# A change to a kernel

A Trainium2 kernel in raw Bass. Each change is traced through the code before it is run; then its result is given, and at the end why.

## The inputs

From the reference program:

~~~python
kernel_name = 'mk_flamingo_gated_d1_seqx_r4_157ac0'
~~~

The reference program's inputs, by name, type and shape:

~~~text
x: float32 [32, 128, 512]
ctx_2048: float32 [32, 128, 512]
g_xattn: float32 [1]
g_ffn: float32 [1]
L0_xattn_Wq: float32 [512, 512]
L0_xattn_bq: float32 [512]
L0_xattn_Wk: float32 [512, 512]
L0_xattn_bk: float32 [512]
L0_xattn_Wv: float32 [512, 512]
L0_xattn_bv: float32 [512]
L0_xattn_Wo: float32 [512, 512]
L0_xattn_bo: float32 [512]
L0_ffn_weight: float32 [512, 512]
L0_ffn_bias: float32 [512]
L0_ffn_x_tensor_scale: float32 []
~~~

## The kernel

This version passes the check below. Parts that the changes do not touch are left out, as marked.

~~~python
from contextlib import ExitStack
import concourse.bass as bass
from concourse import mybir
F32 = mybir.dt.float32
F32R = mybir.dt.float32r
BF16 = mybir.dt.bfloat16
I32 = mybir.dt.int32
ALU = mybir.AluOpType
ACT = mybir.ActivationFunctionType
AX_X = mybir.AxisListType.X
UNROLL = 4
EPS = 1e-5
EXPONENT = 0x7F800000
F8_MAX, F4_MAX = 448.0, 6.0
MASKED = -1e30
class Tile:
    def __init__(self, n, k):
        self.n, self.k = n, k
    def __sub__(self, d):
        return Tile(self.n, self.k - d)
    def __add__(self, d):
        return Tile(self.n, self.k + d)
    def done(self, each=1, ring=1):
        at = (self.k // ring + 1) * each
        return at if self.n is None else self.n * (UNROLL // ring * each) + at
    def link(self, each, j):
        return self.done(each) - (each - j)
    def index(self):
        return self.k if self.n is None else self.n * UNROLL + self.k
def build(nc, x, ctx_in, g_xattn, g_ffn, Wq, bq, Wk, bk, Wv, bv, Wo, bo, Wf, bf, x_scale, out):
    NT, P, D = x.shape
    H, HD = 16, 32
    KC = D // P
    QD = 32
    NQ = P // QD
    NPI = 4
    PAIR = 2 * H
    BLK = 16
    NB = D // BLK
    LAST = NT + 2
    LOOP0 = 6
    LOOPS = (NT - 2 - LOOP0) // UNROLL
    LOOP1 = LOOP0 + UNROLL * LOOPS
    LN, QS = 5, 8
    T0 = Tile(None, 0)
    def valid(t):
        return t.n is not None or 0 <= t.k < NT
    def wait(eng, sem, t, each=1, ring=1):
        if valid(t):
            eng.wait_ge(sem, t.done(each, ring))
    with ExitStack() as stack:
        def sb(name, shape, dt=F32):
            return stack.enter_context(nc.sbuf_tensor(name, shape, dt))
        def sem(name):
            return stack.enter_context(nc.semaphore(name))
        ident = sb("ident", [P, P])
        ident16 = sb("ident16", [P, P], BF16)
        onesR = sb("onesR", [P, P], F32R)
        maskA = sb("maskA", [P, P], BF16)
        maskB = sb("maskB", [P, D], BF16)
        WTh = [sb(f"WTh_{w}", [P, KC, D], F32R) for w in "qkvo"]
        WTl = [sb(f"WTl_{w}", [P, KC, D], F32R) for w in "qkvo"]
        WfT = sb("WfT", [P, KC, D], BF16)
        bias = [sb(f"bias_{w}", [P, D], F32R) for w in "qk"]
        bvB = sb("bvB", [P, D])
        gbo = sb("gbo", [P, D])
        gbf = sb("gbf", [P, D])
        braw = sb("braw", [P, 2, D])
        half = sb("half", [P, 1])
        g2 = sb("g2", [P, 2])
        tg = sb("tg", [P, 2])
# ... lines 72 to 79 left out
        xTh, xTl = sb("xTh", [P, D], F32R), sb("xTl", [P, D], F32R)
        cTh, cTl = sb("cTh", [P, D], F32R), sb("cTl", [P, D], F32R)
        QA = sb("QA", [P, 2, D])
        KA = sb("KA", [P, D])
        KBD = sb("KBD", [P, NQ, D])
        vN = sb("vN", [P, 2, D])
        v_dram = nc.dram_tensor("v_scratch", [2, P, D], F32, kind="Internal").ap()
        VV = sb("VV", [P, 2, D])
        sx = sb("sx", [P, D])
        pe_ = sb("probs", [P, D])
        pn = sb("probs_n", [P, D])
        PT = sb("PT", [P, D])
        PBD = sb("PBD", [P, NQ, D])
        oN = sb("oN", [P, D])
        oTh, oTl = sb("oTh", [P, D], F32R), sb("oTl", [P, D], F32R)
        x1 = sb("x1", [P, D])
        x1b = sb("x1b", [P, 2, D])
        xh2 = sb("xh2", [P, D])
        yq = sb("yq", [P, D])
# ... lines 99 to 107 left out
        ssum = sb("ssum", [P, H])
        srec = sb("srec", [P, H])
        ln1 = sb("ln1", [P, 16])
        ln2 = sb("ln2", [P, 16])
        blk = sb("blk", [P, 8, NB])
        bhi = [oTh, oTl]
        wraw = [sb("wraw0", [P, KC, D]), sb("wraw1", [P, KC, D]), KBD, PBD]
        wraw.append(wraw[0])
        wblk = braw[:, :, :].rearrange("p a (i b) -> p (a i) b", b=KC * NB)
        wf = wraw[4][:, :, :].rearrange("p a k -> p (a k)")
        wy = wraw[1][:, :, :].rearrange("p a k -> p (a k)")
        wdq = wf.bitcast(BF16)[:, 0:KC * D]
        def wb(i):
            return wblk[:, i, :]
        banks = [stack.enter_context(nc.psum_tensor(f"bank{b}", [P, D], F32)) for b in range(8)]
        b_Wo, b_cT, b_Q, b_K, b_V, b_S, b_PV, b_oT = banks
        b_xT, b_F = b_oT, b_K
        WF_BANK = [b_K, b_Wo]
        b_dT = b_cT[:, 0:D // 2].bitcast(BF16)
        W_BANK = [0, 1, 2, 3, 4, 5, 6, 0, 5, 6, 0, 5, 0, 6, 0, 6]
        def bank_free(m):
            return max([n + 1 for n in range(m) if W_BANK[n] == W_BANK[m]], default=0)
        x_in = [sem("x_in0"), sem("x_in1")]
        c_in = [sem("c_in0"), sem("c_in1")]
        v_out = [sem("v_out0"), sem("v_out1")]
        v_in = [sem("v_in0"), sem("v_in1")]
        stored = [sem("stored0"), sem("stored1")]
        small_in, bqk_in, gbo_in, bv_in, gbf_in = sem("small_in"), sem("bqk_in"), sem("gbo_in"), sem("bv_in"), sem("gbf_in")
        w_in, wz = [sem(f"w_in{i}") for i in range(5)], sem("wz")
        set_pool, set_dve, set_act, set_pe = sem("set_pool"), sem("set_dve"), sem("set_act"), sem("set_pe")
        set_hi, set_lo, wq_dve, wq_pool = sem("set_hi"), sem("set_lo"), sem("wq_dve"), sem("wq_pool")
        set_wf, kbd_zero, pbd_zero = sem("set_wf"), sem("kbd_zero"), sem("pbd_zero")
        ln1_dve, ln1_ag, ln1_pow, xhat_ok, xb_ok = sem("ln1_dve"), sem("ln1_ag"), sem("ln1_pow"), sem("xhat_ok"), sem("xb_ok")
        xT_mm, xT_hi, xT_lo = sem("xT_mm"), sem("xT_hi"), sem("xT_lo")
        cT_mm, cT_hi, cT_lo = sem("cT_mm"), sem("cT_hi"), sem("cT_lo")
        Q_mm, K_mm, V_mm = sem("Q_mm"), sem("K_mm"), sem("V_mm")
        QA_ok, KA_ok, KBD_ok, vN_ok, vraw_ok = sem("QA_ok"), sem("KA_ok"), sem("KBD_ok"), sem("vN_ok"), sem("vraw_ok")
        S_mm, max_ok, sx_ok, exp_ok = sem("S_mm"), sem("max_ok"), sem("sx_ok"), sem("exp_ok")
        sum_ok, rec_ok, pn_ok, PT_ok, PBD_ok = sem("sum_ok"), sem("rec_ok"), sem("pn_ok"), sem("PT_ok"), sem("PBD_ok")
        PV_mm, oN_ok, oT_mm, oT_hi, oT_lo = sem("PV_mm"), sem("oN_ok"), sem("oT_mm"), sem("oT_hi"), sem("oT_lo")
        Wo_mm, x1_ok, x1b_ok = sem("Wo_mm"), sem("x1_ok"), sem("x1b_ok")
        ln2_ag, ln2_std = sem("ln2_ag"), sem("ln2_std")
        ln2_dve, ln2_pow, xh2_ok, blk_ok = sem("ln2_dve"), sem("ln2_pow"), sem("xh2_ok"), sem("blk_ok")
        y_ok, ex_ok, cq_ok, sq_ok, rq_ok = sem("y_ok"), sem("ex_ok"), sem("cq_ok"), sem("sq_ok"), sem("rq_ok")
        xdq_ok, dT_mm, xdT_ok, F_mm = sem("xdq_ok"), sem("dT_mm"), sem("xdT_ok"), sem("F_mm")
        fs_ok, out_ok = sem("fs_ok"), sem("out_ok")
        def blocks(ap):
            return ap.rearrange("p (b k) -> p b k", k=BLK)
        def per_block(ap, nb=NB):
            return ap.unsqueeze(2).to_broadcast([P, nb, BLK])
        def groups(ap):
            return ap.rearrange("p (b g) -> p b g", g=PAIR)
        def per_group(ap):
            return ap.unsqueeze(2).to_broadcast([P, H, PAIR])
        def by_head(ap):
            return ap.rearrange("p (h d) -> p h d", d=HD)
        def by_token(ap):
            return ap.rearrange("p (v h) -> p h v", h=H)
        def steps(eng, step, setup=()):
            for s in range(LOOP0):
                step(Tile(None, s))
                if s < len(setup):
                    setup[s]()
            with eng.Fori(0, LOOPS) as n:
                for u in range(UNROLL):
                    step(Tile(n, LOOP0 + u))
            for s in range(LOOP1, LAST + 1):
                step(Tile(None, s))
        block = stack.enter_context(nc.Block())
        @block.sync
        def _(sp):
            def load_w(i, w):
                sp.dma_start(wraw[i][:, :, :], w.rearrange("(a p) k -> p a k", p=P)).then_inc(w_in[i], 16)
            def dram_row(t):
                return t.index() if t.n is None else sp.snap(t.index())
            def load_x(t):
                src = x[dram_row(t), :, :]
                wait(sp, xhat_ok, t - 2)
                wait(sp, xb_ok, t - 2)
                sp.dma_start(xin[:, t.k % 2, :], src).then_inc(x_in[t.k % 2], 16)
            def load_c(t):
                src = ctx_in[dram_row(t), :, :]
                wait(sp, cT_mm, t - 2)
                sp.dma_start(cin[:, t.k % 2, :], src).then_inc(c_in[t.k % 2], 16)
            def load_rows(dst, src, signal):
                sp.dma_start(dst[:, :], src.unsqueeze(0).to_broadcast([P, D])).then_inc(signal, 16)
            load_x(T0)
            load_w(0, Wq)
            load_c(T0)
            load_w(1, Wk)
            load_w(2, Wv)
            load_rows(gbo, bo, gbo_in)
            load_x(T0 + 1)
            load_rows(bvB, bv, bv_in)
            load_c(T0 + 1)
            load_w(3, Wo)
            load_rows(gbf, bf, gbf_in)
            sp.wait_ge(set_pe, KC)
            load_w(4, Wf)
            def step(s):
                if valid(s + 2):
                    load_x(s + 2)
                if valid(s):
                    wait(sp, PV_mm, s - 2)
                if valid(s + 2):
                    load_c(s + 2)
                t = s
                if valid(t):
                    slot = t.k % 2
                    wait(sp, v_in[slot], t - 2, 16, 2)
                    sp.wait_ge(vN_ok, t.done())
                    sp.dma_start(v_dram[slot], vN[:, slot, :]).then_inc(v_out[slot], 16)
                    sp.wait_ge(v_out[slot], t.done(16, 2))
                    sp.dma_start(VV[:, slot, :].rearrange("p (q d) -> p q d", d=HD),
                                 v_dram[slot].rearrange("(q m) (g d) -> (m g) q d", m=2 * NQ, g=H))\
                        .then_inc(v_in[slot], 16)
                t = s - 3
                if valid(t):
                    dst = out[dram_row(t), :, :]
                    sp.wait_ge(out_ok, t.done())
                    sp.dma_start(dst, obuf[:, t.k % 2, :]).then_inc(stored[t.k % 2], 16)
            steps(sp, step)
            for slot in range(2):
                sp.wait_ge(stored[slot], 16 * (NT // 2))
        @block.gpsimd
        def _(pool):
# ... lines 234 to 239 left out
            pool.tensor_copy(ident16[:, :], ident[:, :]).then_inc(set_pool, 1)
            def first_rsqrt(t, stats, chain, signal):
                pool.wait_ge(chain, t.link(LN, 2))
                pool.tensor_tensor(stats[:, 9:10], stats[:, 8:9], half[:, :], ALU.pow).then_inc(signal, 1)
            def residual(t):
                wait(pool, x1_ok, t - 4)
                if t.n is None and t.k == 0:
                    pool.wait_ge(set_dve, 4)
                pool.tensor_tensor(xb[:, t.k % 4, :], xin[:, t.k % 2, :], gbo[:, :], ALU.add).then_inc(xb_ok, 1)
            def wait_normalise(t):
                pool.wait_ge(ln1_dve, t.done(LN))
                wait(pool, xT_mm, t - 2)
            def normalise(t):
                pool.tensor_scalar(xhat[:, t.k % 2, :], xin[:, t.k % 2, :], ln1[:, 11:12], ln1[:, 12:13],
                                   ALU.add, ALU.mult).then_inc(xhat_ok, 1)
            def step(s):
                t = s + 1
# ... lines 257 to 261 left out
                if valid(t):
                    pool.wait_ge(sq_ok, t.done())
                    wait(pool, xdq_ok, t - 1)
                    pool.tensor_tensor(rq[:, :], sq[:, :], cq[:, :], ALU.subtract).then_inc(rq_ok, 1)
                t = s + 1
                if valid(t):
                    normalise(t)
                if s.n is None and s.k == 0:
                    pool.wait_ge(set_pe, 3 * KC)
                    pool.memset(KBD[:, :, :], 0.0).then_inc(kbd_zero, 1)
                if s.n is None and s.k == 1:
                    pool.wait_ge(wq_dve, 3)
# ... lines 274 to 276 left out
                if valid(t):
                    pool.wait_ge(rec_ok, t.done())
                    wait(pool, PT_ok, t - 1)
                    pool.tensor_tensor(groups(pn[:, :]), groups(pe_[:, :]), per_group(srec[:, :]),
                                       ALU.mult).then_inc(pn_ok, 1)
                t = s - 2
                if valid(t):
                    first_rsqrt(t, ln2, ln2_dve, ln2_pow)
                    wait(pool, out_ok, t - 2)
                    if t.n is None and t.k == 0:
                        pool.wait_ge(set_dve, 5)
                    pool.tensor_tensor(x1b[:, t.k % 2, :], x1[:, :], gbf[:, :], ALU.add).then_inc(x1b_ok, 1)
                t = s
                if valid(t):
                    pool.wait_ge(vraw_ok, t.done())
                    if t.n is None and t.k == 0:
                        pool.wait_ge(bv_in, 16)
                    pool.tensor_tensor(vN[:, t.k % 2, :], vN[:, t.k % 2, :], bvB[:, :], ALU.add).then_inc(vN_ok, 1)
                t = s - 3
                if valid(t):
                    pool.wait_ge(fs_ok, t.done())
                    wait(pool, stored[t.k % 2], t - 2, 16, 2)
                    pool.tensor_tensor(obuf[:, t.k % 2, :], fs[:, :], x1b[:, t.k % 2, :], ALU.add)\
                        .then_inc(out_ok, 1)
                t = s - 2
                if valid(t):
                    pool.wait_ge(blk_ok, t.done(QS))
                    wait(pool, sq_ok, t - 1)
                    pool.tensor_tensor(blocks(yq[:, :]), blocks(xh2[:, :]), per_block(blk[:, 7, :]),
                                       ALU.mult).then_inc(y_ok, 1)
            def behind_step0():
                pool.wait_ge(set_pe, 4 * KC)
                pool.memset(PBD[:, :, :], 0.0).then_inc(pbd_zero, 1)
                pool.wait_ge(wq_dve, 2)
                pool.partition_all_reduce(wst[:, 1:2], wst[:, 0:1], P, bass.bass_isa.ReduceOp.max)\
                    .then_inc(wq_pool, 1)
# ... lines 313 to 316 left out
            steps(pool, step, [behind_step0])
        @block.scalar
        def _(act):
            for b, src in enumerate((bq, bk)):
                act.dma_start(braw[0:QD + 1:QD, b, :], src.unsqueeze(0).to_broadcast([2, D])).then_inc(bqk_in, 16)
            for dst, src in ((g2[:, 0:1], g_xattn), (g2[:, 1:2], g_ffn)):
                act.dma_start(dst, src.unsqueeze(0).to_broadcast([P, 1])).then_inc(small_in, 16)
            act.dma_start(ts[:, :], x_scale.to_broadcast([P, 1])).then_inc(small_in, 16)
            def high(i):
                for k in range(KC):
                    m = KC * i + k
                    act.wait_ge(set_pe, m + 1)
                    act.activation(WTh[i][:, k, :], banks[W_BANK[m]][:, :], ACT.Copy).then_inc(set_hi, 1)
            def high_x(t):
                act.wait_ge(xT_mm, t.done())
                wait(act, Q_mm, t - 1)
                act.activation(xTh[:, :], b_xT[:, :], ACT.Copy).then_inc(xT_hi, 1)
            def high_ctx(t):
                act.wait_ge(cT_mm, t.done())
                wait(act, V_mm, t - 1)
                act.activation(cTh[:, :], b_cT[:, :], ACT.Copy).then_inc(cT_hi, 1)
            def weight_f():
                for part, bank in enumerate(WF_BANK):
                    act.wait_ge(set_pe, 4 * KC + part + 1)
                    act.activation(WfT[:, 2 * part:2 * part + 2, :].rearrange("p a n -> p (a n)"),
                                   bank[:, :].bitcast(BF16), ACT.Copy).then_inc(set_wf, 1)
            def step(s):
                t = s - 2
                if valid(t):
                    act.wait_ge(oT_mm, t.done())
                    wait(act, Wo_mm, t - 1)
                    act.activation(oTh[:, :], b_oT[:, :], ACT.Copy).then_inc(oT_hi, 1)
                t = s - 1
                if valid(t):
                    act.wait_ge(sx_ok, t.done())
                    wait(act, pn_ok, t - 1)
                    act.activation(pe_[:, :], sx[:, :], ACT.Exp).then_inc(exp_ok, 1)
                t = s
                if valid(t):
                    act.wait_ge(KA_ok, t.done())
                    wait(act, S_mm, t - 1)
                    if t.n is None and t.k == 0:
                        act.wait_ge(kbd_zero, 1)
                    for j in range(NQ // 2):
                        q = slice(QD * j, QD * j + QD)
                        act.activation(KBD[q, j, :], KA[q, :], ACT.Copy)
                t = s - 3
                if valid(t):
                    act.wait_ge(dT_mm, t.done())
                    wait(act, F_mm, t - 1)
                    act.activation(xdT[:, :], b_dT, ACT.Copy).then_inc(xdT_ok, 1)
                if valid(s + 1):
                    high_x(s + 1)
# ... lines 370 to 384 left out
                if valid(t):
                    act.wait_ge(ln2_std, t.done())
                    wait(act, y_ok, t - 1)
                    act.activation(xh2[:, :], x1[:, :], ACT.Identity, bias=ln2[:, 11:12],
                                   scale=ln2[:, 12:13]).then_inc(xh2_ok, 1)
                t = s
                if valid(t):
                    act.wait_ge(V_mm, t.done())
                    wait(act, v_out[t.k % 2], t - 2, 16, 2)
                    act.activation(vN[:, t.k % 2, :], b_V[:, :], ACT.Copy).then_inc(vraw_ok, 1)
                t = s - 3
                if valid(t):
                    act.wait_ge(F_mm, t.done())
                    wait(act, out_ok, t - 1)
                    act.activation(fs[:, :], b_F[:, :], ACT.Copy, scale=oscale[:, :]).then_inc(fs_ok, 1)
                if valid(s + 1):
                    high_ctx(s + 1)
                t = s
                if valid(t):
                    for j in range(NQ // 2, NQ):
                        q = slice(QD * j, QD * j + QD)
                        last = act.activation(KBD[q, j, :], KA[q, :], ACT.Copy)
                    last.then_inc(KBD_ok, 1)
            high_x(T0)
            high(0)
            act.wait_ge(bqk_in, 16 * 2)
            act.wait_ge(set_dve, 1)
            for b in range(2):
                act.activation(bias[b][0:1, :], braw[0:1, b, :], ACT.Copy).then_inc(set_act, 1)
                act.activation(bhi[b][QD:QD + 1, :], braw[QD:QD + 1, b, :], ACT.Copy).then_inc(set_act, 1)
            act.wait_ge(small_in, 16 * 3)
            act.activation(tg[:, :], g2[:, :], ACT.Tanh).then_inc(set_act, 1)
            high(1)
            high_ctx(T0)
# ... lines 419 to 421 left out
        def _(dve):
            made = [0]
            def chain(ins):
                made[0] += 1
                ins.then_inc(wz, 1)
                dve.wait_ge(wz, made[0])
            def link(ins, signal, t, each, j):
                ins.then_inc(signal, 1)
                dve.wait_ge(signal, t.link(each, j))
            for z in (maskA[:, :], maskB[:, :]):
                dve.memset(z, 0.0)
            for b in range(2):
                dve.memset(bias[b][:, :].bitcast(F32), 0.0)
            chain(dve.memset(onesR[:, :].bitcast(F32), 1.0))
            for row, r in ((0, 0), (QD, 1)):
                dve.memset(maskA[row:row + 1, :].rearrange("p (c r h) -> p c r h", r=2, h=H)[:, :, r, :], 1.0)
                last = dve.memset(maskB[row:row + 1, :].rearrange("p (b r g) -> p b r g", r=2, g=H)[:, :, 1 - r, :],
                                  MASKED)
            last.then_inc(set_dve, 1)
            def biases():
                for b in range(2):
                    dve.wait_ge(set_act, 2 + 2 * b)
                    dve.tensor_tensor(bias[b][QD:QD + 1, :], braw[QD:QD + 1, b, :], bhi[b][QD:QD + 1, :].bitcast(F32),
                                      ALU.subtract).then_inc(set_dve, 1)
            def gated(bias_rows, landed, gate):
                dve.wait_ge(landed, 16)
                dve.wait_ge(set_act, 5)
                dve.tensor_scalar(bias_rows[:, :], bias_rows[:, :], gate, None, ALU.mult).then_inc(set_dve, 1)
            def low(i):
                for k in range(KC):
                    m = KC * i + k
                    dve.wait_ge(set_hi, m + 1)
                    dve.tensor_tensor(WTl[i][:, k, :], banks[W_BANK[m]][:, :], WTh[i][:, k, :].bitcast(F32),
                                      ALU.subtract).then_inc(set_lo, 1)
            def weight_max():
                dve.wait_ge(w_in[4], 16)
                chain(dve.tensor_reduce(wb(0), blocks(wf), AX_X, ALU.max, apply_absolute_value=True))
                dve.tensor_reduce(wst[:, 0:1], wb(0), AX_X, ALU.max).then_inc(wq_dve, 2)
# ... lines 460 to 475 left out
            def weight_values():
                dve.wait_ge(wq_pool, 2)
                chain(dve.tensor_scalar(wf.bitcast(I32), wy.bitcast(I32), EXPONENT, None, ALU.bitwise_and))
                chain(dve.tensor_scalar(wf, wf, 1.0, 1.5 * 2.0 ** 22, ALU.max, ALU.mult))
                chain(dve.scalar_tensor_tensor(out=wy, in0=wy, scalar=-F4_MAX, in1=wf, op0=ALU.max, op1=ALU.add))
            def weight_values_out():
                chain(dve.tensor_tensor(wy, wy, wf, ALU.subtract))
                dve.scalar_tensor_tensor(out=blocks(wdq), in0=blocks(wy), scalar=F4_MAX, in1=per_block(wb(5), KC * NB),
                                         op0=ALU.min, op1=ALU.mult).then_inc(wq_dve, 1)
            def aggregate(t, w, links, ag):
                dve.wait_ge(links, t.link(LN, 1))
                dve.memset(w[:, 14:15], 0.0)
                dve.bn_aggr(w[:, 6:8], w[:, 0:6]).then_inc(ag, 1)
            def variance(t, w, links, ag):
                dve.wait_ge(ag, t.done())
                dve.tensor_scalar(w[:, 8:9], w[:, 7:8], EPS, None, ALU.add).then_inc(links, 1)
            def newton(t, w, links, power, mean):
                dve.wait_ge(power, t.done())
                dve.scalar_tensor_tensor(out=w[:, 10:11], in0=w[:, 9:10], scalar=w[:, 8:9], in1=w[:, 9:10],
                                         op0=ALU.mult, op1=ALU.mult).then_inc(links, 1)
                mean()
                dve.wait_ge(links, t.link(LN, 3))
                link(dve.tensor_scalar(w[:, 13:14], w[:, 10:11], -0.5, 1.5, ALU.mult, ALU.add), links, t, LN, 4)
                dve.tensor_tensor(w[:, 12:13], w[:, 9:10], w[:, 13:14], ALU.mult).then_inc(links, 1)
            def ln1_stats(t):
                dve.wait_ge(x_in[t.k % 2], t.done(16, 2))
                wait(dve, xhat_ok, t - 1)
                dve.bn_stats(ln1[:, 0:6], xin[:, t.k % 2, :]).then_inc(ln1_dve, 1)
            def ln1_aggregate(t):
                aggregate(t, ln1, ln1_dve, ln1_ag)
            def ln1_variance(t):
                variance(t, ln1, ln1_dve, ln1_ag)
            def ln1_scale(t):
                newton(t, ln1, ln1_dve, ln1_pow,
                       lambda: dve.tensor_scalar(ln1[:, 11:12], ln1[:, 6:7], -1.0, None, ALU.mult))
            def low_ctx(t):
                dve.wait_ge(cT_hi, t.done())
                dve.tensor_tensor(cTl[:, :], b_cT[:, :], cTh[:, :].bitcast(F32), ALU.subtract).then_inc(cT_lo, 1)
            def low_x(t):
                dve.wait_ge(xT_hi, t.done())
                wait(dve, Q_mm, t - 1)
                dve.tensor_tensor(xTl[:, :], b_xT[:, :], xTh[:, :].bitcast(F32), ALU.subtract).then_inc(xT_lo, 1)
            def step(s):
                t = s - 2
                if valid(t):
                    dve.wait_ge(PV_mm, t.done())
                    wait(dve, oT_mm, t - 1)
                    dve.transpose(by_head(oN[:, :]), by_token(b_PV[:, :])).then_inc(oN_ok, 1)
                if valid(s + 1):
                    ln1_stats(s + 1)
                t = s - 3
                if valid(t):
                    dve.wait_ge(y_ok, t.done())
                    wait(dve, rq_ok, t - 1)
                    dve.tensor_scalar(ex[:, :].bitcast(I32), yq[:, :].bitcast(I32), EXPONENT, None,
                                      ALU.bitwise_and).then_inc(ex_ok, 1)
# ... lines 532 to 534 left out
                if valid(t):
                    dve.wait_ge(ex_ok, t.done())
                    dve.tensor_scalar(cq[:, :], ex[:, :], 1.0, 1.5 * 2.0 ** 22, ALU.max, ALU.mult).then_inc(cq_ok, 1)
                if valid(s + 1):
                    ln1_variance(s + 1)
                t = s - 3
                if valid(t):
                    dve.wait_ge(cq_ok, t.done())
                    dve.scalar_tensor_tensor(out=sq[:, :], in0=yq[:, :], scalar=-F4_MAX, in1=cq[:, :],
                                             op0=ALU.max, op1=ALU.add).then_inc(sq_ok, 1)
                if valid(s + 1):
                    ln1_scale(s + 1)
# ... lines 547 to 551 left out
                if valid(t):
                    dve.wait_ge(S_mm, t.done())
                    dve.tensor_reduce(smax[:, :], groups(b_S[:, :]), AX_X, ALU.max).then_inc(max_ok, 1)
                    dve.wait_ge(max_ok, t.done())
                    wait(dve, exp_ok, t - 1)
                    dve.tensor_tensor(groups(sx[:, :]), groups(b_S[:, :]), per_group(smax[:, :]),
                                      ALU.subtract).then_inc(sx_ok, 1)
                t = s - 2
                if valid(t):
                    dve.wait_ge(oT_hi, t.done())
                    wait(dve, Wo_mm, t - 1)
                    dve.tensor_tensor(oTl[:, :], b_oT[:, :], oTh[:, :].bitcast(F32), ALU.subtract).then_inc(oT_lo, 1)
                t = s - 3
                if valid(t):
                    dve.wait_ge(rq_ok, t.done())
                    wait(dve, dT_mm, t - 1)
                    dve.scalar_tensor_tensor(out=blocks(xdq[:, :]), in0=blocks(rq[:, :]), scalar=F4_MAX,
                                             in1=per_block(blk[:, 5, :]), op0=ALU.min, op1=ALU.mult)\
                        .then_inc(xdq_ok, 1)
                t = s - 1
                if valid(t):
                    dve.wait_ge(exp_ok, t.done())
                    dve.tensor_reduce(ssum[:, :], groups(pe_[:, :]), AX_X, ALU.add).then_inc(sum_ok, 1)
                    dve.wait_ge(sum_ok, t.done())
                    wait(dve, pn_ok, t - 1)
                    dve.reciprocal(srec[:, :], ssum[:, :]).then_inc(rec_ok, 1)
                t = s
                if valid(t):
                    dve.wait_ge(K_mm, t.done())
                    wait(dve, KBD_ok, t - 1)
                    dve.transpose(by_token(KA[:, :]), by_head(b_K[:, :])).then_inc(KA_ok, 1)
                t = s - 1
                if valid(t):
                    dve.wait_ge(pn_ok, t.done())
                    wait(dve, PBD_ok, t - 1)
                    dve.transpose(PT[:, :], pn[:, :]).then_inc(PT_ok, 1)
                t = s - 2
                if valid(t):
# ... lines 590 to 593 left out
                    dve.scalar_tensor_tensor(out=x1[:, :], in0=b_Wo[:, :], scalar=tg[:, 0:1], in1=xb[:, t.k % 4, :],
                                             op0=ALU.mult, op1=ALU.add).then_inc(x1_ok, 1)
                t = s - 2
                if valid(t):
# ... lines 598 to 602 left out
                    low_x(s + 1)
                if s.n is None and s.k == 0:
                    low(3)
                t = s - 2
                if valid(t):
                    newton(t, ln2, ln2_dve, ln2_pow,
                           lambda: dve.scalar_tensor_tensor(out=ln2[:, 15:16], in0=ln2[:, 6:7], scalar=-1.0,
                                                            in1=ln2[:, 9:10], op0=ALU.mult, op1=ALU.mult))
                    dve.tensor_tensor(ln2[:, 11:12], ln2[:, 15:16], ln2[:, 13:14], ALU.mult).then_inc(ln2_std, 1)
                t = s
                if valid(t):
                    dve.wait_ge(Q_mm, t.done())
                    wait(dve, S_mm, t - 2)
                    dve.transpose(by_token(QA[:, t.k % 2, :]), by_head(b_Q[:, :])).then_inc(QA_ok, 1)
                t = s - 2
                if valid(t):
                    def b(i):
                        return blk[:, i, :]
                    dve.wait_ge(xh2_ok, t.done())
                    dve.tensor_reduce(b(0), blocks(xh2[:, :]), AX_X, ALU.max, apply_absolute_value=True)\
                        .then_inc(blk_ok, 1)
                if valid(s + 1):
                    low_ctx(s + 1)
                if valid(t):
                    dve.wait_ge(blk_ok, t.link(QS, 1))
                    link(dve.tensor_scalar(b(1), b(0), k6[:, 0:1], F8_MAX, ALU.mult, ALU.min), blk_ok, t, QS, 2)
                    link(dve.tensor_scalar(b(2).bitcast(I32), b(1).bitcast(I32), EXPONENT, None, ALU.bitwise_and),
# ... lines 630 to 634 left out
                    link(dve.tensor_scalar(b(6), b(5), 2.0 ** -9, ts[:, :], ALU.max, ALU.mult), blk_ok, t, QS, 7)
                    wait(dve, y_ok, t - 1)
                    dve.reciprocal(b(7), b(6)).then_inc(blk_ok, 1)
            ln1_stats(T0)
            ln1_aggregate(T0)
            ln1_variance(T0)
            ln1_scale(T0)
            low_x(T0)
            low(0)
            biases()
            low(1)
            low_ctx(T0)
            gated(gbo, gbo_in, tg[:, 0:1])
            def behind_step0():
                gated(gbf, gbf_in, tg[:, 1:2])
                weight_max()
            steps(dve, step, [behind_step0, weight_values, weight_values_out])
        @block.tensor
        def _(pe):
            def weight(i):
                pe.wait_ge(w_in[i], 16)
                for k in range(KC):
                    m = KC * i + k
                    if bank_free(m):
                        pe.wait_ge(set_lo, bank_free(m))
                    for a in range(KC):
                        last = pe.transpose(banks[W_BANK[m]][:, P * a:P * a + P], wraw[i][:, a, P * k:P * k + P],
                                            ident[:, :])
                    last.then_inc(set_pe, 1)
            def weight_f():
                rows = wdq.rearrange("p (a k) -> p a k", a=KC)
                pe.wait_ge(wq_dve, 4)
                for part, bank in enumerate(WF_BANK):
                    if part == 0:
                        pe.wait_ge(KA_ok, 4)
                    else:
                        pe.wait_ge(x1_ok, 2)
# ... lines 672 to 677 left out
            def transpose_x(t):
                pe.wait_ge(xhat_ok, t.done())
                if valid(t - 3):
                    pe.wait_ge(oT_lo, (t - 3).done())
                else:
                    wait(pe, xT_lo, t - 1)
                for k in range(KC):
                    last = pe.transpose(b_xT[:, P * k:P * k + P], xhat[:, t.k % 2, P * k:P * k + P], ident[:, :])
                last.then_inc(xT_mm, 1)
            def transpose_ctx(t):
                pe.wait_ge(c_in[t.k % 2], t.done(16, 2))
                if valid(t - 4):
                    pe.wait_ge(xdT_ok, (t - 4).done())
                elif valid(t - 1):
                    pe.wait_ge(cT_lo, (t - 1).done())
                else:
                    pe.wait_ge(set_lo, 2)
                for k in range(KC):
                    last = pe.transpose(b_cT[:, P * k:P * k + P], cin[:, t.k % 2, P * k:P * k + P], ident[:, :])
                last.then_inc(cT_mm, 1)
            def project(bank, hi, lo, i, signal, b=None):
                if b is not None:
                    pe.matmul(bank[:, :], onesR[:, :], b[:, :], start=True, stop=False)
                for k in range(KC):
                    h_, l_ = hi[:, P * k:P * k + P], lo[:, P * k:P * k + P]
                    pe.matmul(bank[:, :], h_, WTh[i][:, k, :], start=(b is None and k == 0), stop=False)
                    pe.matmul(bank[:, :], h_, WTl[i][:, k, :], start=False, stop=False)
                    last = pe.matmul(bank[:, :], l_, WTh[i][:, k, :], start=False, stop=(k == KC - 1))
                last.then_inc(signal, 1)
            def step(s):
                t = s
                if valid(t):
                    if t.n is None and t.k == 0:
                        pe.wait_ge(set_dve, 3)
                        pe.wait_ge(set_act, 4)
                        pe.wait_ge(set_lo, KC)
                    pe.wait_ge(xT_lo, t.done())
                    wait(pe, QA_ok, t - 1)
                    project(b_Q, xTh, xTl, 0, Q_mm, bias[0])
                t = s - 1
                if valid(t):
                    pe.wait_ge(KBD_ok, t.done())
                    pe.wait_ge(QA_ok, t.done())
                    if valid(t - 1):
                        pe.wait_ge(sx_ok, (t - 1).done())
                    else:
                        pe.wait_ge(set_dve, 1)
                        pe.wait_ge(set_lo, 3 * KC)
                    pe.matmul(b_S[:, :], maskA[:, :], maskB[:, :], start=True, stop=False, skip_group_check=True)
                    for pair in range(NPI * NQ):
                        pi, c = pair // NQ, pair % NQ
                        cols = slice(PAIR * pair, PAIR * pair + PAIR)
                        last = pe.matmul(b_S[QD * c:QD * c + QD, P * pi:P * pi + P], QA[:, t.k % 2, cols],
                                         KBD[:, :, cols], start=False, stop=(pair == NPI * NQ - 1),
                                         skip_group_check=True)
                    last.then_inc(S_mm, 1)
                t = s - 2
                if valid(t):
# ... lines 736 to 744 left out
                if valid(t):
# ... lines 746 to 750 left out
                        pe.wait_ge(fs_ok, (t - 4).done())
                    else:
                        wait(pe, KA_ok, t - 1)
                    project(b_K, cTh, cTl, 1, K_mm, bias[1])
                t = s - 2
                if valid(t):
                    pe.wait_ge(oT_lo, t.done())
# ... lines 758 to 765 left out
                if valid(t):
                    pe.wait_ge(xdq_ok, t.done())
                    if valid(t + 3):
                        pe.wait_ge(cT_lo, (t + 3).done())
                    else:
                        pe.wait_ge(xdT_ok, (t - 1).done())
                    for k in range(KC):
                        last = pe.transpose(b_dT[:, P * k:P * k + P], xdq[:, P * k:P * k + P], ident16[:, :])
                    last.then_inc(dT_mm, 1)
                if valid(s + 1):
                    transpose_x(s + 1)
# ... lines 777 to 781 left out
                if valid(t):
                    if t.n is None and t.k == 0:
                        pe.wait_ge(set_lo, 3 * KC)
                    wait(pe, vraw_ok, t - 1)
                    project(b_V, cTh, cTl, 2, V_mm)
                t = s - 3
                if valid(t):
# ... lines 789 to 791 left out
                    if valid(t + 3):
                        pe.wait_ge(KA_ok, (t + 3).done())
                    else:
                        pe.wait_ge(fs_ok, (t - 1).done())
# ... lines 796 to 822 left out
_INS = ["x", "ctx_2048", "g_xattn", "g_ffn", "L0_xattn_Wq", "L0_xattn_bq", "L0_xattn_Wk", "L0_xattn_bk",
        "L0_xattn_Wv", "L0_xattn_bv", "L0_xattn_Wo", "L0_xattn_bo", "L0_ffn_weight", "L0_ffn_bias",
        "L0_ffn_x_tensor_scale"]
def kernel(**inputs):
# ... lines 827 to 832 left out
    for name in _INS:
# ... lines 834 to 837 left out
        args.append(nc.dram_tensor(f"in_{name}", a.shape, _mybir.dt.from_np(a.dtype), kind="ExternalInput").ap())
    shape = arrays["in_x"].shape
    args.append(nc.dram_tensor("out", shape, _mybir.dt.from_np(_np.dtype("float32")), kind="ExternalOutput").ap())
# ... lines 841 to 844 left out
~~~

## The check

Each version is built for the chip and then run in the instruction-level simulator with its race detector on. The run must end, and the outputs must be finite and agree with the reference within bounds. A version can fail by a data race, a semaphore race, a deadlock, NaN or inf, wrong values, a read of memory that it has not written, or a refusal by the build. The simulator fills memory that was never written with NaN and refuses most reads of bytes that still belong to an earlier tile. The race detector takes semaphore waits and drains, with what follows from them, as order. Queue order serves between TensorE's matmuls and transposes, except in the row-tile case below; on another engine it does not order a compute instruction's write after an earlier compute instruction's read, whatever the distance. It also counts as data races, when nothing orders them, two engines on one PSUM bank and 32-partition quadrant, reads included; two matmuls from different row tiles of one tiling mode into one bank and quadrant; and two Pool instructions in which different Q7 cores both read or both write the same 16 partitions, the cores being counted from each operand's start partition. A wait on an engine's compute instruction covers its earlier compute instructions. Most reads of SBUF or PSUM bytes last written under another tensor's name are refused, padding included.

## Change 1, to the kernel above

~~~diff
--- before.py
+++ after.py
@@ -55,17 +55,16 @@
             return stack.enter_context(nc.semaphore(name))
         ident = sb("ident", [P, P])
         ident16 = sb("ident16", [P, P], BF16)
-        onesR = sb("onesR", [P, P], F32R)
         maskA = sb("maskA", [P, P], BF16)
         maskB = sb("maskB", [P, D], BF16)
         WTh = [sb(f"WTh_{w}", [P, KC, D], F32R) for w in "qkvo"]
         WTl = [sb(f"WTl_{w}", [P, KC, D], F32R) for w in "qkvo"]
         WfT = sb("WfT", [P, KC, D], BF16)
-        bias = [sb(f"bias_{w}", [P, D], F32R) for w in "qk"]
+        bqA, bkA = sb("bqA", [P, D]), sb("bkA", [P, D])
         bvB = sb("bvB", [P, D])
         gbo = sb("gbo", [P, D])
         gbf = sb("gbf", [P, D])
-        braw = sb("braw", [P, 2, D])
+        wblk = sb("wblk", [P, 8, KC * NB])
         half = sb("half", [P, 1])
         g2 = sb("g2", [P, 2])
         tg = sb("tg", [P, 2])
@@ -110,10 +109,8 @@
         ln1 = sb("ln1", [P, 16])
         ln2 = sb("ln2", [P, 16])
         blk = sb("blk", [P, 8, NB])
-        bhi = [oTh, oTl]
         wraw = [sb("wraw0", [P, KC, D]), sb("wraw1", [P, KC, D]), KBD, PBD]
         wraw.append(wraw[0])
-        wblk = braw[:, :, :].rearrange("p a (i b) -> p (a i) b", b=KC * NB)
         wf = wraw[4][:, :, :].rearrange("p a k -> p (a k)")
         wy = wraw[1][:, :, :].rearrange("p a k -> p (a k)")
         wdq = wf.bitcast(BF16)[:, 0:KC * D]
@@ -132,7 +129,7 @@
         v_out = [sem("v_out0"), sem("v_out1")]
         v_in = [sem("v_in0"), sem("v_in1")]
         stored = [sem("stored0"), sem("stored1")]
-        small_in, bqk_in, gbo_in, bv_in, gbf_in = sem("small_in"), sem("bqk_in"), sem("gbo_in"), sem("bv_in"), sem("gbf_in")
+        small_in, bq_in, bk_in, gbo_in, bv_in, gbf_in = sem("small_in"), sem("bq_in"), sem("bk_in"), sem("gbo_in"), sem("bv_in"), sem("gbf_in")
         w_in, wz = [sem(f"w_in{i}") for i in range(5)], sem("wz")
         set_pool, set_dve, set_act, set_pe = sem("set_pool"), sem("set_dve"), sem("set_act"), sem("set_pe")
         set_hi, set_lo, wq_dve, wq_pool = sem("set_hi"), sem("set_lo"), sem("wq_dve"), sem("wq_pool")
@@ -141,7 +138,7 @@
         xT_mm, xT_hi, xT_lo = sem("xT_mm"), sem("xT_hi"), sem("xT_lo")
         cT_mm, cT_hi, cT_lo = sem("cT_mm"), sem("cT_hi"), sem("cT_lo")
         Q_mm, K_mm, V_mm = sem("Q_mm"), sem("K_mm"), sem("V_mm")
-        QA_ok, KA_ok, KBD_ok, vN_ok, vraw_ok = sem("QA_ok"), sem("KA_ok"), sem("KBD_ok"), sem("vN_ok"), sem("vraw_ok")
+        QA_ok, KA_ok, Qb_ok, Kb_ok, KBD_ok, vN_ok, vraw_ok, bias_ok = sem("QA_ok"), sem("KA_ok"), sem("Qb_ok"), sem("Kb_ok"), sem("KBD_ok"), sem("vN_ok"), sem("vraw_ok"), sem("bias_ok")
         S_mm, max_ok, sx_ok, exp_ok = sem("S_mm"), sem("max_ok"), sem("sx_ok"), sem("exp_ok")
         sum_ok, rec_ok, pn_ok, PT_ok, PBD_ok = sem("sum_ok"), sem("rec_ok"), sem("pn_ok"), sem("PT_ok"), sem("PBD_ok")
         PV_mm, oN_ok, oT_mm, oT_hi, oT_lo = sem("PV_mm"), sem("oN_ok"), sem("oT_mm"), sem("oT_hi"), sem("oT_lo")
@@ -201,6 +198,8 @@
             load_rows(bvB, bv, bv_in)
             load_c(T0 + 1)
             load_w(3, Wo)
+            load_rows(pe_, bq, bq_in)
+            load_rows(pn, bk, bk_in)
             load_rows(gbf, bf, gbf_in)
             sp.wait_ge(set_pe, KC)
             load_w(4, Wf)
@@ -244,7 +243,7 @@
             def residual(t):
                 wait(pool, x1_ok, t - 4)
                 if t.n is None and t.k == 0:
-                    pool.wait_ge(set_dve, 4)
+                    pool.wait_ge(set_dve, 2)
                 pool.tensor_tensor(xb[:, t.k % 4, :], xin[:, t.k % 2, :], gbo[:, :], ALU.add).then_inc(xb_ok, 1)
             def wait_normalise(t):
                 pool.wait_ge(ln1_dve, t.done(LN))
@@ -279,31 +278,41 @@
                     wait(pool, PT_ok, t - 1)
                     pool.tensor_tensor(groups(pn[:, :]), groups(pe_[:, :]), per_group(srec[:, :]),
                                        ALU.mult).then_inc(pn_ok, 1)
+                t = s
+                if valid(t):
+                    if t.n is None and t.k == 0:
+                        pool.wait_ge(bias_ok, 2)
+                    pool.wait_ge(KA_ok, t.done())
+                    pool.tensor_tensor(KA[:, :], KA[:, :], bkA[:, :], ALU.add).then_inc(Kb_ok, 1)
                 t = s - 2
                 if valid(t):
                     first_rsqrt(t, ln2, ln2_dve, ln2_pow)
                     wait(pool, out_ok, t - 2)
                     if t.n is None and t.k == 0:
-                        pool.wait_ge(set_dve, 5)
+                        pool.wait_ge(set_dve, 3)
                     pool.tensor_tensor(x1b[:, t.k % 2, :], x1[:, :], gbf[:, :], ALU.add).then_inc(x1b_ok, 1)
+                t = s
+                if valid(t):
+                    pool.wait_ge(QA_ok, t.done())
+                    pool.tensor_tensor(QA[:, t.k % 2, :], QA[:, t.k % 2, :], bqA[:, :], ALU.add).then_inc(Qb_ok, 1)
                 t = s
                 if valid(t):
                     pool.wait_ge(vraw_ok, t.done())
                     if t.n is None and t.k == 0:
                         pool.wait_ge(bv_in, 16)
                     pool.tensor_tensor(vN[:, t.k % 2, :], vN[:, t.k % 2, :], bvB[:, :], ALU.add).then_inc(vN_ok, 1)
+                t = s - 2
+                if valid(t):
+                    pool.wait_ge(blk_ok, t.done(QS))
+                    wait(pool, sq_ok, t - 1)
+                    pool.tensor_tensor(blocks(yq[:, :]), blocks(xh2[:, :]), per_block(blk[:, 7, :]),
+                                       ALU.mult).then_inc(y_ok, 1)
                 t = s - 3
                 if valid(t):
                     pool.wait_ge(fs_ok, t.done())
                     wait(pool, stored[t.k % 2], t - 2, 16, 2)
                     pool.tensor_tensor(obuf[:, t.k % 2, :], fs[:, :], x1b[:, t.k % 2, :], ALU.add)\
                         .then_inc(out_ok, 1)
-                t = s - 2
-                if valid(t):
-                    pool.wait_ge(blk_ok, t.done(QS))
-                    wait(pool, sq_ok, t - 1)
-                    pool.tensor_tensor(blocks(yq[:, :]), blocks(xh2[:, :]), per_block(blk[:, 7, :]),
-                                       ALU.mult).then_inc(y_ok, 1)
             def behind_step0():
                 pool.wait_ge(set_pe, 4 * KC)
                 pool.memset(PBD[:, :, :], 0.0).then_inc(pbd_zero, 1)
@@ -317,8 +326,6 @@
             steps(pool, step, [behind_step0])
         @block.scalar
         def _(act):
-            for b, src in enumerate((bq, bk)):
-                act.dma_start(braw[0:QD + 1:QD, b, :], src.unsqueeze(0).to_broadcast([2, D])).then_inc(bqk_in, 16)
             for dst, src in ((g2[:, 0:1], g_xattn), (g2[:, 1:2], g_ffn)):
                 act.dma_start(dst, src.unsqueeze(0).to_broadcast([P, 1])).then_inc(small_in, 16)
             act.dma_start(ts[:, :], x_scale.to_broadcast([P, 1])).then_inc(small_in, 16)
@@ -351,15 +358,6 @@
                     act.wait_ge(sx_ok, t.done())
                     wait(act, pn_ok, t - 1)
                     act.activation(pe_[:, :], sx[:, :], ACT.Exp).then_inc(exp_ok, 1)
-                t = s
-                if valid(t):
-                    act.wait_ge(KA_ok, t.done())
-                    wait(act, S_mm, t - 1)
-                    if t.n is None and t.k == 0:
-                        act.wait_ge(kbd_zero, 1)
-                    for j in range(NQ // 2):
-                        q = slice(QD * j, QD * j + QD)
-                        act.activation(KBD[q, j, :], KA[q, :], ACT.Copy)
                 t = s - 3
                 if valid(t):
                     act.wait_ge(dT_mm, t.done())
@@ -389,6 +387,15 @@
                                    scale=ln2[:, 12:13]).then_inc(xh2_ok, 1)
                 t = s
                 if valid(t):
+                    act.wait_ge(Kb_ok, t.done())
+                    wait(act, S_mm, t - 1)
+                    if t.n is None and t.k == 0:
+                        act.wait_ge(kbd_zero, 1)
+                    act.activation(KBD[0:QD, 0, :], KA[0:QD, :], ACT.Copy)
+                if valid(s + 1):
+                    high_ctx(s + 1)
+                t = s
+                if valid(t):
                     act.wait_ge(V_mm, t.done())
                     wait(act, v_out[t.k % 2], t - 2, 16, 2)
                     act.activation(vN[:, t.k % 2, :], b_V[:, :], ACT.Copy).then_inc(vraw_ok, 1)
@@ -397,21 +404,14 @@
                     act.wait_ge(F_mm, t.done())
                     wait(act, out_ok, t - 1)
                     act.activation(fs[:, :], b_F[:, :], ACT.Copy, scale=oscale[:, :]).then_inc(fs_ok, 1)
-                if valid(s + 1):
-                    high_ctx(s + 1)
-                t = s
-                if valid(t):
-                    for j in range(NQ // 2, NQ):
+                t = s
+                if valid(t):
+                    for j in range(1, NQ):
                         q = slice(QD * j, QD * j + QD)
                         last = act.activation(KBD[q, j, :], KA[q, :], ACT.Copy)
                     last.then_inc(KBD_ok, 1)
             high_x(T0)
             high(0)
-            act.wait_ge(bqk_in, 16 * 2)
-            act.wait_ge(set_dve, 1)
-            for b in range(2):
-                act.activation(bias[b][0:1, :], braw[0:1, b, :], ACT.Copy).then_inc(set_act, 1)
-                act.activation(bhi[b][QD:QD + 1, :], braw[QD:QD + 1, b, :], ACT.Copy).then_inc(set_act, 1)
             act.wait_ge(small_in, 16 * 3)
             act.activation(tg[:, :], g2[:, :], ACT.Tanh).then_inc(set_act, 1)
             high(1)
@@ -428,24 +428,20 @@
             def link(ins, signal, t, each, j):
                 ins.then_inc(signal, 1)
                 dve.wait_ge(signal, t.link(each, j))
-            for z in (maskA[:, :], maskB[:, :]):
-                dve.memset(z, 0.0)
-            for b in range(2):
-                dve.memset(bias[b][:, :].bitcast(F32), 0.0)
-            chain(dve.memset(onesR[:, :].bitcast(F32), 1.0))
+            dve.memset(maskA[:, :], 0.0)
+            chain(dve.memset(maskB[:, :], 0.0))
             for row, r in ((0, 0), (QD, 1)):
                 dve.memset(maskA[row:row + 1, :].rearrange("p (c r h) -> p c r h", r=2, h=H)[:, :, r, :], 1.0)
                 last = dve.memset(maskB[row:row + 1, :].rearrange("p (b r g) -> p b r g", r=2, g=H)[:, :, 1 - r, :],
                                   MASKED)
             last.then_inc(set_dve, 1)
             def biases():
-                for b in range(2):
-                    dve.wait_ge(set_act, 2 + 2 * b)
-                    dve.tensor_tensor(bias[b][QD:QD + 1, :], braw[QD:QD + 1, b, :], bhi[b][QD:QD + 1, :].bitcast(F32),
-                                      ALU.subtract).then_inc(set_dve, 1)
+                for raw, dst, landed in ((pe_, bqA, bq_in), (pn, bkA, bk_in)):
+                    dve.wait_ge(landed, 16)
+                    dve.transpose(by_token(dst[:, :]), by_head(raw[:, :])).then_inc(bias_ok, 1)
             def gated(bias_rows, landed, gate):
                 dve.wait_ge(landed, 16)
-                dve.wait_ge(set_act, 5)
+                dve.wait_ge(set_act, 1)
                 dve.tensor_scalar(bias_rows[:, :], bias_rows[:, :], gate, None, ALU.mult).then_inc(set_dve, 1)
             def low(i):
                 for k in range(KC):
@@ -561,6 +557,18 @@
                     dve.wait_ge(oT_hi, t.done())
                     wait(dve, Wo_mm, t - 1)
                     dve.tensor_tensor(oTl[:, :], b_oT[:, :], oTh[:, :].bitcast(F32), ALU.subtract).then_inc(oT_lo, 1)
+                t = s - 1
+                if valid(t):
+                    dve.wait_ge(exp_ok, t.done())
+                    dve.tensor_reduce(ssum[:, :], groups(pe_[:, :]), AX_X, ALU.add).then_inc(sum_ok, 1)
+                    dve.wait_ge(sum_ok, t.done())
+                    wait(dve, pn_ok, t - 1)
+                    dve.reciprocal(srec[:, :], ssum[:, :]).then_inc(rec_ok, 1)
+                t = s
+                if valid(t):
+                    dve.wait_ge(K_mm, t.done())
+                    wait(dve, KBD_ok, t - 1)
+                    dve.transpose(by_token(KA[:, :]), by_head(b_K[:, :])).then_inc(KA_ok, 1)
                 t = s - 3
                 if valid(t):
                     dve.wait_ge(rq_ok, t.done())
@@ -568,18 +576,6 @@
                     dve.scalar_tensor_tensor(out=blocks(xdq[:, :]), in0=blocks(rq[:, :]), scalar=F4_MAX,
                                              in1=per_block(blk[:, 5, :]), op0=ALU.min, op1=ALU.mult)\
                         .then_inc(xdq_ok, 1)
-                t = s - 1
-                if valid(t):
-                    dve.wait_ge(exp_ok, t.done())
-                    dve.tensor_reduce(ssum[:, :], groups(pe_[:, :]), AX_X, ALU.add).then_inc(sum_ok, 1)
-                    dve.wait_ge(sum_ok, t.done())
-                    wait(dve, pn_ok, t - 1)
-                    dve.reciprocal(srec[:, :], ssum[:, :]).then_inc(rec_ok, 1)
-                t = s
-                if valid(t):
-                    dve.wait_ge(K_mm, t.done())
-                    wait(dve, KBD_ok, t - 1)
-                    dve.transpose(by_token(KA[:, :]), by_head(b_K[:, :])).then_inc(KA_ok, 1)
                 t = s - 1
                 if valid(t):
                     dve.wait_ge(pn_ok, t.done())
@@ -641,11 +637,11 @@
             ln1_scale(T0)
             low_x(T0)
             low(0)
-            biases()
             low(1)
             low_ctx(T0)
             gated(gbo, gbo_in, tg[:, 0:1])
             def behind_step0():
+                biases()
                 gated(gbf, gbf_in, tg[:, 1:2])
                 weight_max()
             steps(dve, step, [behind_step0, weight_values, weight_values_out])
@@ -695,12 +691,10 @@
                 for k in range(KC):
                     last = pe.transpose(b_cT[:, P * k:P * k + P], cin[:, t.k % 2, P * k:P * k + P], ident[:, :])
                 last.then_inc(cT_mm, 1)
-            def project(bank, hi, lo, i, signal, b=None):
-                if b is not None:
-                    pe.matmul(bank[:, :], onesR[:, :], b[:, :], start=True, stop=False)
+            def project(bank, hi, lo, i, signal):
                 for k in range(KC):
                     h_, l_ = hi[:, P * k:P * k + P], lo[:, P * k:P * k + P]
-                    pe.matmul(bank[:, :], h_, WTh[i][:, k, :], start=(b is None and k == 0), stop=False)
+                    pe.matmul(bank[:, :], h_, WTh[i][:, k, :], start=(k == 0), stop=False)
                     pe.matmul(bank[:, :], h_, WTl[i][:, k, :], start=False, stop=False)
                     last = pe.matmul(bank[:, :], l_, WTh[i][:, k, :], start=False, stop=(k == KC - 1))
                 last.then_inc(signal, 1)
@@ -708,16 +702,14 @@
                 t = s
                 if valid(t):
                     if t.n is None and t.k == 0:
-                        pe.wait_ge(set_dve, 3)
-                        pe.wait_ge(set_act, 4)
                         pe.wait_ge(set_lo, KC)
                     pe.wait_ge(xT_lo, t.done())
                     wait(pe, QA_ok, t - 1)
-                    project(b_Q, xTh, xTl, 0, Q_mm, bias[0])
+                    project(b_Q, xTh, xTl, 0, Q_mm)
                 t = s - 1
                 if valid(t):
                     pe.wait_ge(KBD_ok, t.done())
-                    pe.wait_ge(QA_ok, t.done())
+                    pe.wait_ge(Qb_ok, t.done())
                     if valid(t - 1):
                         pe.wait_ge(sx_ok, (t - 1).done())
                     else:
@@ -751,7 +743,7 @@
                         pe.wait_ge(fs_ok, (t - 4).done())
                     else:
                         wait(pe, KA_ok, t - 1)
-                    project(b_K, cTh, cTl, 1, K_mm, bias[1])
+                    project(b_K, cTh, cTl, 1, K_mm)
                 t = s - 2
                 if valid(t):
                     pe.wait_ge(oT_lo, t.done())
~~~

### Trace

**1. The diff, hunk by hunk.**
- Buffers: `onesR`, `bias[]`, `braw` and `bhi` go. `bqA`, `bkA` ([P, D] fp32) and `wblk` [P, 8, KC*NB] come.
- Semaphores: `bqk_in` is split into `bq_in` and `bk_in`; `Qb_ok`, `Kb_ok` and `bias_ok` are new.
- SP: `load_rows(pe_, bq, bq_in)` and `load_rows(pn, bk, bk_in)` are added before `gbf`.
- Pool: the `set_dve` thresholds become 2 and 3. In-place adds on `KA` (`Kb_ok`) and `QA` (`Qb_ok`) are added. The `yq` block moves ahead of the `obuf` block.
- ACT: the bias copies and bias DMAs go. The first `KBD` copy moves behind `xh2` and waits on `Kb_ok`. `high_ctx(s + 1)` now sits directly after it. Copies 1 to 3 stay last.
- DVE: the memsets shrink. `biases()` becomes two transposes that increment `bias_ok`, and its call moves from the preamble into `behind_step0`. The softmax sum and the `KA` transpose move ahead of `xdq`.
- PE: the bias matmul goes, and `start=(k == 0)`. The S matmul waits on `Qb_ok`.

**2. Space and `wblk`.** D = H*HD = 512, so KC = 4 and NB = 32. The old `braw` was 2*512*4 = 4096 bytes per partition; `wblk` is 8*128*4 = 4096. `bqA` and `bkA` replace two F32R rows of equal size, and `onesR` frees 512 bytes. `wb(i)` still gives [P, 128]. The footprint shrinks.

**3. Renumbered counts.** `set_dve`: the mask setup gives 1, `gated(gbo)` 2, `gated(gbf)` 3. `residual` waits for 2 and `x1b` for 3, which agree. `set_act`: four bias increments are gone, so the Tanh is increment 1, and `gated` waits for 1. The PE's removed `set_dve, 3` and `set_act, 4` guarded only the bias rows; the masks are still guarded by `pe.wait_ge(set_dve, 1)` at the first S matmul. All of these agree.

**4. Mask memsets.** Is the zeroing of `maskA` ordered before its rows are rewritten? `chain` is on the second memset, and a wait on an engine's compute instruction covers its earlier compute instructions. `chain(dve.memset(maskB[:, :], 0.0))` closes it.

**5. Are the bias values right?** `pe_` holds bq on every partition. `dve.transpose(by_token(dst[:, :]), by_head(raw[:, :]))` has the same views as the `KA` and `QA` transposes. Rearranging and adding commute, so `KA + bkA` is the transposed K plus its bias. The operands are SBUF fp32, legal for Pool. The values would be right.

**6. `KA` and `QA` hazards.** DVE rewrites `KA` at t after `KBD_ok` for t-1. ACT raised that after waiting on `Kb_ok` for t-1, so Pool's write is ordered too. `QA` slot t%2 is rewritten after `S_mm` for t-2, and that matmul waited on `Qb_ok` for t-2. For a middle trip, t = 7, the waits are `KBD_ok` >= 7 and `S_mm` >= 6. No race is left here.

**7. `project` without the bias.** With `start=(k == 0)` the first matmul opens the bank's group, as it already did for V. The bank is free through `wait(pe, QA_ok, t - 1)`. This is sound.

**8. Who feeds `bias_ok`, and when?** Its only increments are in `biases()`, one per transpose. The call is now the first line of DVE's `behind_step0`. `steps` runs `step(Tile(None, s))` and only then `setup[s]()`. So both increments come after every DVE instruction of step 0, because the DVE queue is in order.

**9. Who waits for it in step 0?** Pool at s = 0, t = 0: `pool.wait_ge(bias_ok, 2)`, then `pool.wait_ge(KA_ok, t.done())`, then the `KA` add that raises `Kb_ok` to 1. Pool therefore needs DVE to finish its whole step 0. Does DVE's step 0 need anything that lies behind this Pool add?

**10. DVE step 0 by hand.** At s = 0 the blocks for s-1, s-2 and s-3 are not valid. The printed ones that remain:
- the `ln1` work for t = 1;
- `KA` for t = 0, needing `K_mm` >= 1;
- `low_x(1)`, needing `xT_hi` >= 2;
- `low(3)`;
- `QA` for t = 0, needing `Q_mm` >= 1;
- `low_ctx(s + 1)` with s + 1 = 1.

The last begins `dve.wait_ge(cT_hi, t.done())`, and for k = 1 `done()` is 2.

**11. Who raises `cT_hi` to 2?** Only `high_ctx` increments it. `high_ctx(T0)` in the ACT preamble gives 1; `high_ctx(1)` in ACT's step 0 gives 2. In the new ACT step the block in front of it is:
- `act.wait_ge(Kb_ok, t.done())`, at t = 0 `Kb_ok` >= 1;
- `act.activation(KBD[0:QD, 0, :], KA[0:QD, :], ACT.Copy)`;
- then `high_ctx(s + 1)`.

The Trainium skill, on PSUM, calls the ScalarE, VectorE and GpSimd queues strict FIFO, so `high_ctx(1)` cannot pass that wait.

**12. The cycle.** DVE at `low_ctx(1)` waits for `cT_hi` = 2. ACT must first pass `Kb_ok` >= 1. Pool must first pass `bias_ok` >= 2. DVE supplies that only in `biases()`, after `low_ctx(1)`. Could an alternative source break it? Before the change `set_dve` ran 1 mask, 2 biases, then 4 for `gbo` and 5 for `gbf`, so `biases` was called once, at the line the diff removes. `Kb_ok` has a single increment. The cycle has no other exit.

**13. Was the old order free of it?** Before, `KBD` waited on `KA_ok`, raised by DVE well before `low_ctx`, and the biases were made in the DVE preamble. So the new wait in ACT's step 0 and the later call make the cycle together.

**14. Other places.** In steady state `xdq` behind `KA` needs `K_mm`, which the PE issues before the dT transpose; that is acyclic. `yq` before `obuf` needs `blk_ok` for s-2, which does not depend on `out_ok` for s-3. `pe_` and `pn` are first rewritten in step 1, behind Pool's `bias_ok` wait or behind DVE's own later work, so no race arises earlier. Part of kernel, step and weight_f is left out; no unseen line is needed for the cycle.

**15. Weighing.** One fault was found, and it holds on every schedule: in step 0 DVE, ACT and Pool each wait on the next. Nothing found earlier would stop the run first. The forecast is that the run never gets past step 0 and is reported as a deadlock.

Verdict before the run: it deadlocks (chance of passing: 3 in 100).

### Result

The version deadlocked.

~~~text
DeadlockException: Deadlock detected!
simulate(): machine quiescent with 8 timeline(s) still parked — deadlock:
  Core 0: ACT waits for PL, PL waits for DVE, DVE waits for ACT.
  The program has branches, so an instruction said to be still to come may never run.
  Core 0: ACT is stuck at I-745 (EventSemaphore, just before kernel.py:394): Kb_ok (Sem150) is 0 and must be >= 1. PL I-303 (TensorTensor, kernel.py:286) would add 1, but comes 1 instruction after I-302, where PL is stuck; 11 more instructions would add to it.
  Core 0: PL is stuck at I-302 (EventSemaphore, just before kernel.py:286): bias_ok (Sem154) is 0 and must be >= 2. DVE I-1284 (StreamTranspose, kernel.py:441) would add 1, but comes 1 instruction after I-1282, where DVE is stuck; 1 more instruction would add to it.
  Core 0: DVE is stuck at I-1282 (TensorTensor, kernel.py:509): cT_hi (Sem142) is 1 and must be >= 2. ACT I-749 (Activation, kernel.py:344) would add 1, but comes 3 instructions after I-745, where ACT is stuck; 10 more instructions would add to it.
  Core 0: SP is stuck at I-73 (DMACopy, kernel.py:218): vN_ok (Sem152) is 0 and must be >= 1. PL I-308 (TensorTensor, kernel.py:303) would add 1, but comes 4 instructions after I-302, where PL is stuck; 11 more instructions would add to it.
  Core 0: PE is stuck at I-2673 (EventSemaphore, just before kernel.py:718): KBD_ok (Sem151) is 0 and must be >= 1. ACT I-754 (Activation, kernel.py:411) would add 1, but comes 7 instructions after I-745, where ACT is stuck; 11 more instructions would add to it.
~~~

## Trying a fix

Step 12 of the trace found this cycle. ACT holds at Kb_ok 0 of 1, PL at bias_ok 0 of 2, and DVE at cT_hi 1 of 2, with `biases()` still behind it. The call has to precede DVE's step 0, so it returns to the preamble.

~~~diff
--- before.py
+++ after.py
@@ -641,6 +641,6 @@
             low_ctx(T0)
             gated(gbo, gbo_in, tg[:, 0:1])
+            biases()
             def behind_step0():
-                biases()
                 gated(gbf, gbf_in, tg[:, 1:2])
                 weight_max()
~~~

Both transposes now run before `low_ctx(1)` and need only `bq_in` and `bk_in`, whose loads SP issues before its `set_pe` wait. `bias_ok` still reaches 2, and `set_dve` keeps its order of 1, 2, 3. The first writes of `pe_` and `pn` follow later DVE signals, so they stay ordered. No buffer is added. The remaining risk is a second fault in the reordered steps or in left-out lines. Chance of passing: 88 in 100.

The patched version passed the check.

The pass confirms that `biases()` ahead of step 0 breaks the cycle; the patched version was not run on a chip. It cures the fault, but DVE's step 0 now starts only after `bq_in` and `bk_in`. "The call has to precede DVE's step 0" is too strict: before `low_ctx(s + 1)`, say after `low(3)`, is early enough. "The first writes of `pe_` and `pn`" are the loads; the writes meant are the first in step 1.

## Why change 1 failed

The deciding rule is that a queue runs in order: an increment behind a parked instruction cannot arrive. The Trainium skill's PSUM page calls the ScalarE, VectorE and GpSimd queues strict FIFO. Before the change, the early call of `biases()` and a `KBD` copy that waited on `KA_ok` protected these lines. A chip would be harmed too: the cycle is in the program, and the skill's page on hangs names unsatisfiable waits as a cause.

The trace in hindsight. The forecast was right, and by the true cause; steps 8 to 12 decided it. Two slips are harmless to the forecast. Step 1 says that copies 1 to 3 stay last, but copy 1 was in the earlier block (`range(NQ // 2)`) and moved to the end. Step 3 says that the removed waits guarded only the bias rows, but `pe.wait_ge(set_dve, 3)` also put the bias matmul behind the memset of `onesR`; that buffer is gone too. The result settles step 10's reliance on partly left-out DVE lines: DVE did pass `low(3)` and reach `low_ctx`. Step 14's account of the other reorderings rests partly on left-out lines; the patched version keeps those reorderings and passed in the simulator. The trace named no second fault, and the run showed none.

To carry over. When an increment is moved later in a queue, or another queue gains a wait on it, follow that wait through every in-order queue behind it, and see whether anything in front of the increment needs something that lies past the wait.
